# A change to a kernel

A Trainium2 kernel in raw Bass. Each change is traced through the code before it is run; then its result is given, and at the end why.

## The inputs

From the reference program:

~~~python
kernel_name = 'mk_flamingo_gated_d4_seqx_r8_8317c4'
~~~

The reference program's inputs, by name, type and shape:

~~~text
x: float32 [4, 256, 128]
ctx_1024: float32 [4, 256, 128]
mask_1x1xSxS2_ik1: int32 [1, 1, 256, 256]
g_xattn: float32 [4]
g_ffn: float32 [4]
L0_xattn_wq: float32 [128, 128]
L0_xattn_wk: float32 [128, 128]
L0_xattn_wv: float32 [128, 128]
L0_xattn_wo: float32 [128, 128]
L0_ffn_classifier_weight: float32 [40, 128]
L0_ffn_e_score_correction_bias: float32 [40]
L0_ffn_gate_up_proj: float32 [40, 128, 128]
L0_ffn_down_proj: float32 [32, 128, 64]
L1_xattn_Wq: float32 [128, 128]
L1_xattn_bq: float32 [128]
L1_xattn_Wk: float32 [128, 128]
L1_xattn_bk: float32 [128]
L1_xattn_Wv: float32 [128, 128]
L1_xattn_bv: float32 [128]
L1_xattn_Wo: float32 [128, 128]
L1_xattn_bo: float32 [128]
L1_ffn_gate_w: float32 [16, 128]
L1_ffn_w_gate_up: float32 [16, 128, 128]
L1_ffn_w_down: float32 [16, 64, 128]
L1_ffn_shared_w_gate: float32 [352, 128]
L1_ffn_shared_w_up: float32 [352, 128]
L1_ffn_shared_w_down: float32 [128, 352]
L1_ffn_shared_gate_w: float32 [1, 128]
L2_xattn_w_q: float32 [128, 128]
L2_xattn_w_kv: float32 [128, 16]
L2_xattn_w_o: float32 [128, 128]
L2_ffn_ws1: float32 [128, 128]
L2_ffn_bs1: float32 [128]
L2_ffn_ws2: float32 [128, 128]
L2_ffn_bs2: float32 [128]
L2_ffn_We1: float32 [31, 128, 128]
L2_ffn_Be1: float32 [31, 128]
L2_ffn_We2: float32 [31, 128, 128]
L2_ffn_Be2: float32 [31, 128]
L2_ffn_Wr: float32 [128, 31]
L2_ffn_br: float32 [31]
L3_xattn_wq: float32 [128, 128]
L3_xattn_bq: float32 [128]
L3_xattn_wk: float32 [128, 128]
L3_xattn_bk: float32 [128]
L3_xattn_wv: float32 [128, 128]
L3_xattn_bv: float32 [128]
L3_xattn_wo: float32 [128, 128]
L3_xattn_bo: float32 [128]
L3_ffn_Wg: float32 [128, 8]
L3_ffn_W1: float32 [8, 128, 256]
L3_ffn_b1: float32 [8, 256]
L3_ffn_W2: float32 [8, 256, 128]
L3_ffn_b2: float32 [8, 128]
~~~

## The kernel

This version passes the check below. Parts that the changes do not touch are left out, as marked.

~~~python
from contextlib import ExitStack
import numpy as np
import concourse.bass as bass
from concourse import mybir
B, S, D, H, HD = 4, 256, 128, 16, 8
N = B * S
P = 128
NT = N // P
TB = S // P
NHALF, HALF = 2, 512
HGRP = 4
KSLOTS = 3
# ... lines 13 to 28 left out
C_ID, C_DFT, C_INV, C_BLK, C_DPOS, C_IOTA, C_ID3, C_SGN, C_KB, C_BAND = 0, 128, 640, 1408, 1424, 1425, 1433, 1465, 1469, 1472
KB_COL = {1: 0, 2: 2, 3: 1}
WIDE = HGRP * P
BROWS = 2 * WIDE + 2 * P
C_ALL = C_BAND + TB * S
NW, WQ, WK = 4, S // 4, S // 2
# ... lines 35 to 37 left out
def build(nc, t, out):
# ... lines 39 to 41 left out
    with ctx:
# ... lines 43 to 48 left out
        xhi, xlo = sb("xhi", [P, N], f32r), sb("xlo", [P, N], f32r)
        wpair = sb("wpair", [P, 2, 2, GLU_COLS], f32r)
        wqpair = sb("wqpair", [P, 2, WIDE], f32r)
# ... lines 52 to 54 left out
        consts = sb("consts", [P, C_ALL])
# ... lines 56 to 72 left out
        brow = sb("brow", [P, BROWS], f32r)
        ones2 = sb("ones2", [P, HALF], f32r)
# ... lines 75 to 92 left out
        qst = sb("qst", [P, HGRP, N], f32r)
# ... lines 94 to 103 left out
        negmax = sb("negmax", [P, B, TB, H])
        nmpart = sb("nmpart", [P, 4 * B, TB, 2, HGRP], f32r)
# ... lines 106 to 123 left out
        act_first = [oT[:, 0:HALF], oT[:, HALF:N], kfull[:, 0, :], kfull[:, 1, :]]
        row_pair = wqpair[0:2 * EP, :, :]
# ... lines 126 to 131 left out
        umask = consts[:, C_DFT:C_DFT + B * TB * H * 9].rearrange("p (b q n) -> p b q n", b=B, q=TB)
        masked = consts[:, C_BAND:C_BAND + TB * S].bitcast(bf16).rearrange("p (j n) -> p j n", j=4)
# ... lines 134 to 149 left out
        key_hi = {1: qst[:, 0, :], 2: hid_hi[0:HD, 2:4, :].rearrange("p a n -> p (a n)"), 3: qst[:, 2, :]}
        key_lo = {1: qst[:, 1, :], 2: hid_lo[0:HD, 2:4, :].rearrange("p a n -> p (a n)"), 3: qst[:, 3, :]}
        brow_in = pT[0:2, 5:8, :].rearrange("p a n -> p (a n)")[:, 0:BROWS]
        PS = ctx.enter_context(nc.psum_tensor("PS", [P, 8, HALF], f32))
# ... lines 154 to 164 left out
        ln_xlo, wq_split = sem("ln_xlo"), sem("wq_split")
        masks_ready, vall_set, biased = (sem(n) for n in ("masks_ready", "vall_set", "biased"))
        ld_bias, bias_rows, ld_nat, ld_rest = sem("ld_bias"), sem("bias_rows"), sem("ld_nat"), sem("ld_rest")
        kv_mm, kv_hi, kv_rest, kv_out = sem("kv_mm"), sem("kv_hi"), sem("kv_rest"), sem("kv_out")
        k_saved = [None] + [sem(f"k_saved{L}") for L in range(1, 4)]
        v_in = sem("v_in")
# ... lines 171 to 179 stand in the diff
        emask_in, nmstep = sem("emask_in"), sem("nmstep")
        at_nmd = [sem(f"at_nmd{g}") for g in range(4)]
        rt = {n: sem("rt_" + n) for n in ("logits", "shift", "exp", "tab", "tr", "hi", "lo")}
# ... lines 183 to 192 left out
        before = [[sum(len(range(k, ROUTE[M]["ENT"], RING)) for M in range(L)) for k in range(RING)] for L in range(4)]
# ... lines 194 to 197 left out
                  len(range(BY_PE + (k - BY_PE) % RING, ROUTE[L]["ENT"], RING)) for k in range(RING)] for L in range(4)]
        loads_before = [[sum(loads[M][k] for M in range(L)) for k in range(RING)] for L in range(4)]
        U_BANK = (0, 1, 5, 7)
# ... lines 201 to 207 stand in the diff
        k_before = [sum(c[0] == "k" for c in chunks[:n]) for n in range(len(chunks) + 1)]
        keys_done = {1: 2, 3: 9, 2: 11}
        kz_full = {1: [64] * B, 2: [128] + [0] * (B - 1), 3: [192] + [128] * (B - 1)}
# ... lines 211 to 226 stand in the diff
                return PS[:, 2 + part, :]
            return PS[:, 3 if s > 1 and s % 2 == 1 and part == 0 else 6 + part, :]
        def output_bank(L, b, q):
# ... lines 230 to 250 left out
        def _(sp):
            sp.dma_start(x[:, :, :], t["x"]).then_inc(ld_x, 16)
            sp.dma_start(ctx_tok[:, :, :], t["ctx_tok"]).then_inc(ld_ctx, 16)
            sp.dma_start(brow_in, t["brow"]).then_inc(ld_bias, 16)
# ... lines 255 to 271 left out
            def flag_keys():
                sp.wait_ge(kz_set, 10)
                blocks = kz[:, :, :, :].rearrange("p s h n -> p (s h) n")
                for j in range(HGRP):
                    rows = slice(32 * j + SROWS, 32 * j + SROWS + 2)
                    sp.dma_start(blocks[rows, j:KSLOTS * H:HGRP, :].bitcast(f32),
                                 ones2[rows, 0:S].unsqueeze(1).broadcast_to([2, KSLOTS * HGRP, S]).bitcast(f32)).then_inc(kz_flag, 16)
# ... lines 279 to 282 left out
            def shift_windows():
# ... lines 284 to 286 left out
                for n in (1, 2):
                    first = P - WSTART[n]
                    sp.dma_start(win[0:first, :, n, :], win[P - first:P, :, 0, :]).then_inc(v_in, 16)
                    sp.dma_start(win[first:P, :, n, :], win[0:P - first, :, NW - 1, :]).then_inc(v_in, 16)
            def stack_keys(L, batches):
                sp.wait_ge(k_saved[L], 48)
                sp.wait_ge(at["st"], earlier(L)["st"] + max(0, H * (batches[0] - KSLOTS + 1)))
# ... lines 294 to 367 left out
            def attention(L):
                A, pre = at, earlier(L)
                for G in range(4 * B):
                    b, a = divmod(G, 4)
                    sp.wait_ge(A["nmc"], pre["nmc"] + G + 1)
                    for part in range(2):
                        rows = slice(SROWS + part, P, 32)
                        dst = qwin[rows, G, :] if L == 2 else qst[rows, a, b * S:(b + 1) * S]
                        sp.dma_start(dst.bitcast(f32), nmT[part * HGRP:(part + 1) * HGRP, a, :]).then_inc(at_nmd[a], 16)
# ... lines 377 to 394 left out
        def _(pool):
# ... lines 396 to 398 left out
            pool.memset(brow[:, :].bitcast(f32), 0.0).then_inc(set_pool, 1)
            pool.memset(ones2[:, :].bitcast(f32), 1.0).then_inc(set_pool, 1)
            def layer_norm(s):
                for part in range(len(ln_parts(s))):
                    pool.wait_ge(ln_var, ln_count(s, part))
                    c = slice(*ln_parts(s)[part])
                    pool.tensor_tensor(rstd[:, c], veps[:, c], mhalf[:, c], ALU.pow).then_inc(ln_rstd, 1)
            def split_weights(L, glu):
                M, n = mo[L], ROUTE[L]["ENT"]
                ups = 2 * P if glu else P
                def split(step, slot, pair, c, ready):
# ... lines 410 to 413 left out
                    pool.tensor_tensor(wpair[:, pair, 1, c], ring[:, slot, c], wpair[:, pair, 0, c].bitcast(f32),
                                       ALU.subtract).then_inc(ready, 1)
                def hidden_part(e, slot, full, first=False):
# ... lines 417 to 419 left out
                    split(max(2 * e, 1) if first else 2 * e, slot, slot % 2, slice(0, ups), M["wup"])
                def result_part(e, slot, last, first=False):
                    if not first:
                        pool.wait_ge(M["y"], 2 * e - 2 + UP_AHEAD)
                    split(2 * e + (2 if last else 3), slot, slot % 2, slice(ups, ups + P), M["wdown"])
# ... lines 425 to 429 left out
                for e in range(RING):
# ... lines 431 to 433 left out
                    if e == 0:
                        layer_norm(2 * L + 1)
# ... lines 436 to 452 left out
            def split_query_weights(L):
                pool.wait_ge(ld_out[L], 32 if L == 2 else 48)
                if L == 2:
# ... lines 456 to 462 stand in the diff
                                   ALU.subtract).then_inc(wq_split, 1)
            def split_maxima(L):
                for G in range(4 * B):
                    b, g = divmod(G, 4)
                    done = 4 * B * (L - 1) + G
                    nm, part = negmax[:, b, :, 4 * g:4 * g + 4], nmpart[:, G, :, :, :]
                    pool.wait_ge(at["mx"], earlier(L)["mx"] + (2 * G + 2 if L == 2 else 4 * G + 4))
                    if L > 1:
                        pool.wait_ge(at["nmt"], (L - 1) * adds["nmt"])
                    if L == 3:
                        pool.wait_ge(emask_in, G + 1)
                    pool.tensor_copy(part[:, :, 0, :], nm).then_inc(nmstep, 1)
                    pool.wait_ge(nmstep, done + 1)
                    pool.tensor_tensor(part[:, :, 1, :], nm, part[:, :, 0, :].bitcast(f32),
                                       ALU.subtract).then_inc(at["nmp"], 1)
                    pool.wait_ge(at["nmp"], done + 1)
            def output_bias(L):
                if L == 2:
                    return
                n = 0 if L == 1 else 2
                pool.wait_ge(ld_out[L], 48)
                pool.wait_ge(gate_ready, 1)
                pool.tensor_scalar(bo[L][:, :], bo[L][:, :], gtan[:, L:L + 1], None, ALU.mult).then_inc(biased, 1)
                pool.wait_ge(biased, n + 1)
                pool.wait_ge(ln_xn, NT * (2 * L + 1))
                pool.tensor_tensor(x[:, :, :], x[:, :, :], bo[L][:, :].unsqueeze(1).broadcast_to([P, NT, D]),
                                   ALU.add).then_inc(biased, 1)
            for L in range(1, 4):
                pool.memset(vall[L][:, :, :, 8:9], 1.0).then_inc(vall_set, 1)
            for L in range(1, 4):
                pool.memset(vflat[L][:, v_cols[L]:], 0.0).then_inc(vall_set, 1)
            pool.memset(kz[:, 0, 0:H // 2, :].bitcast(f32), 0.0).then_inc(kz_set, 1)
            pool.wait_ge(set_pool, 5)
            layer_norm(0)
            split_weights(0, True)
            for L in range(1, 4):
                split_query_weights(L)
                layer_norm(2 * L)
                output_bias(L)
                split_maxima(L)
                split_weights(L, L < 2)
        @block.tensor
        def _(pe):
            def keep_busy(bank, count):
                for _ in range(count):
                    pe.matmul(PS[:, bank, :], zerob[:, 0:P], zerob[:, :], start=True, stop=True, skip_group_check=True)
            def layer_norm(s, parts=(0, 1)):
                for part in parts:
                    a, z = ln_parts(s)[part]
                    pe.wait_ge(ln_xn, NT * s + z)
                    for k in range(z - a):
                        o = turned(s, part)[:, k * P:(k + 1) * P]
                        if s == 4:
                            o = turned(s, part)[:, k // 2 * S:(k // 2 + 1) * S].rearrange("p (n t q) -> p n t q", n=NW, t=TB)[:, :, k % 2, :]
                        mm = pe.transpose(o, xn[:, a + k, :], ident)
                    mm.then_inc(ln_tr, 1)
            def key_value(n):
# ... lines 520 to 525 left out
                if kind == "k":
                    pe.wait_ge(ld_att[L], 32)
                    mm = pe.matmul(o[0:wk[L].shape[1], :], wk[L][:, :], ctxT[:, hf * HALF:(hf + 1) * HALF], start=True,
                                   stop=False, skip_group_check=True)
                else:
# ... lines 531 to 533 left out
                    pe.matmul(o, ones2[:, 0:P], brow[:, r:r + P].unsqueeze(1).broadcast_to([P, 4, P]),
# ... lines 535 to 557 left out
            def autocorrelation():
# ... lines 559 to 561 left out
                def dft_tokens(src, bank, hf, done):
# ... lines 563 to 566 left out
                    mm.then_inc(done, 1)
                def project(src, bank, w, done):
                    for f in range(2):
# ... lines 570 to 572 left out
                        mm.then_inc(done, 1)
# ... lines 574 to 622 left out
            def route(L, part):
# ... lines 624 to 626 left out
                pe.wait_ge(ln_xlo, ln_count(2 * L + 1, part, 1))
# ... lines 628 to 760 left out
            def attention(L):
                A = at
                pre = earlier(L)
                def keys_of(b, h):
                    return kz[:, b % KSLOTS, h, :]
                def count_masked(b):
                    for q in range(TB):
                        for k in range(TB):
                            mm = pe.matmul(PS[:, U_BANK[b], q * H * 9:(q + 1) * H * 9],
# ... lines 770 to 789 stand in the diff
                    for b in range(2):
                        count_masked(b)
                layer_norm(2 * L, (0,))
# ... lines 793 to 797 left out
                for a in range(HGRP if L == 2 else HGRP - 1):
                    project_queries(0, a, 2 + a)
                if L == 3:
                    count_masked(3)
                    pe.wait_ge(A["ue"], 3)
                if L == 2:
                    layer_norm(4, (1,))
# ... lines 805 to 811 stand in the diff
                        pe.wait_ge(kz_in[b], kz_full[L][b])
                    if v >= 2:
                        pe.wait_ge(A["mx"], pre["mx"] + v - 1)
                    for q in range(TB):
                        mm = pe.matmul(PS[:, v % 2, q * S:(q + 1) * S],
                                       qst[:, h // HGRP, b * S + q * P:b * S + (q + 1) * P], keys_of(b, h),
                                       start=True, stop=True)
                    mm.then_inc(A["s"], 1)
                def window_maxima(v):
                    G, pair = divmod(v, 2)
                    b, n = divmod(G, NW)
                    if n == 0:
                        pe.wait_ge(A["qe"], pre["qe"] + HGRP * (b // 2) + 2 * pair + 2)
                    if v == 0:
                        pe.wait_ge(kz_in[0], kz_full[2][0])
                    if v >= 2:
                        pe.wait_ge(A["mx"], pre["mx"] + v - 1)
                    pe.matmul(PS[:, v % 2, :], identb[:, :], band_q[:, n, :].unsqueeze(1).broadcast_to([P, HGRP, WK]),
                              start=True, stop=False, skip_group_check=True)
                    pe.matmul(PS[:, v % 2, :], qwin[:, G, pair * P:(pair + 1) * P],
                              kz[:, 0, HGRP * b:HGRP * (b + 1), in_window(0, n)], start=False, stop=True,
                              skip_group_check=True).then_inc(A["s"], 1)
                def window_scores(w):
                    G, pair = divmod(w, 2)
                    b, n = divmod(G, NW)
                    if pair == 0:
                        pe.wait_ge(at_nmd[G % 4], 32 * (B * (L - 1) + G // 4 + 1))
                    if w >= 2:
                        pe.wait_ge(A["p"], pre["p"] + w - 1)
                    pe.matmul(PS[:, 2 + w % 2, :], identb[:, :], band_k[:, n, :].unsqueeze(1).broadcast_to([P, 2 * HGRP, WQ]),
                              start=True, stop=False, skip_group_check=True)
                    for jj in range(2):
                        mm = pe.matmul(PS[:, 2 + w % 2, jj * S:(jj + 1) * S], kz[:, 0, HGRP * b + 2 * pair + jj, in_window(0, n)],
                                       qwin[:, G, :], start=False, stop=(jj == 1), skip_group_check=True)
                    mm.then_inc(A["st"], 1)
                def window_values(pair):
                    b = pair // 2
                    pe.wait_ge(A["p"], pre["p"] + 4 * pair + 4)
# ... lines 850 to 856 stand in the diff
                        for j in range(HGRP):
                            mm = pe.matmul(PS[32 * j:32 * j + 32, 4 + n // 2, (n % 2) * S:(n % 2 + 1) * S],
                                           vflat[2][:, 9 * G:9 * G + 32], pT[:, (2 * G + j // 2) % 8, (j % 2) * S:(j % 2 + 1) * S],
                                           start=True, stop=True, skip_group_check=True)
                    mm.then_inc(A["pv"], 1)
                def turn_max(G):
                    pe.wait_ge(A["nmp"], pre["nmp"] + G + 1)
                    if G >= 1:
                        pe.wait_ge(A["nmc"], pre["nmc"] + G)
                    for q in range(TB):
                        mm = pe.transpose(PS[0:2 * HGRP, 6, q * P:(q + 1) * P],
                                          nmpart[:, G, q, :, :].bitcast(f32).rearrange("p a n -> p (a n)"), ident)
                    mm.then_inc(A["nmt"], 1)
                def shifted_scores(w):
                    b, h = divmod(w, H)
# ... lines 872 to 879 left out
                    for k in range(TB):
                        mm = pe.matmul(PS[:, 2 + w % 2, k * S:(k + 1) * S],
                                       keys_of(b, h)[:, k * P:(k + 1) * P], qst[:, h // HGRP, b * S:(b + 1) * S], start=(L == 1), stop=True,
                                       skip_group_check=True)
                    mm.then_inc(A["st"], 1)
                def weigh_values(b, g):
                    pe.wait_ge(A["p"], pre["p"] + H * b + 4 * g + 4)
                    if g == 0:
# ... lines 888 to 894 stand in the diff
                            v = 9 * ((TB * b + k) * H + h)
                            mm = pe.matmul(PS[32 * j:32 * j + 32, 4 + g // 2, (g % 2) * S:(g % 2 + 1) * S],
                                           vflat[L][:, v:v + 32], pT[:, (H * b + h) % 8, k * S:(k + 1) * S],
                                           start=(k == 0), stop=(k == TB - 1), skip_group_check=True)
                    mm.then_inc(A["pv"], 1)
                def turn_outputs(b, q, pair):
                    bank = output_bank(L, b, q)
                    if q == 0 and pair == 0:
                        pe.wait_ge(A["oe"], pre["oe"] + b + 1)
                    if bank == 3:
                        pe.wait_ge(A["p"], pre["p"] + adds_of[L]["p"])
# ... lines 906 to 912 stand in the diff
                        mm.then_inc(A["ot"], 1)
                def turn_normalised(part):
                    a, z = output_parts(L)[part]
                    pe.wait_ge(A["on"], pre["on"] + z)
                    if part == 0:
                        pe.wait_ge(A["mx"], pre["mx"] + adds_of[L]["mx"])
# ... lines 919 to 923 left out
                def project_outputs(part):
                    a, z = output_parts(L)[part]
                    pe.wait_ge(A["fin_e"], pre["fin_e"] + part + 1)
                    if z == NT:
                        pe.wait_ge(A["p"], pre["p"] + adds_of[L]["p"])
# ... lines 929 to 932 left out
                def loop():
                    for p in range(NU + LAG):
                        if p < NU:
                            max_scores(p)
# ... lines 937 to 947 stand in the diff
                            if w >= 5 and w % 4 == 1:
                                weigh_values(*divmod((w - 5) // 4, 4))
# ... lines 950 to 962 left out
                    layer_norm(2 * L + 1, (0,))
# ... lines 964 to 966 left out
                def window_loop():
                    for p in range(NUW + LAGW):
                        if p < NUW:
                            window_maxima(p)
                        if p in (2, 3, 5, 6):
                            a = (2, 3, 5, 6).index(p)
                            project_queries(1, a, 4 + a % 2)
# ... lines 974 to 976 left out
                        if w >= 0:
# ... lines 978 to 980 left out
                            if w in (14, 18, 22, 26, 29, 31):
                                for pair in range(2):
                                    turn_outputs(*divmod((14, 18, 22, 26, 29, 31).index(w), TB), pair)
# ... lines 984 to 1036 left out
        def _(act):
            def layer_norm(s, parts=(0, 1)):
                for part in parts:
                    act.wait_ge(ln_tr, ln_count(s, part, 1))
                    act.activation(xhi[:, columns(s, part)], turned(s, part), ACT.Copy).then_inc(ln_xhi, 1)
            def key_high(n):
# ... lines 1043 to 1045 left out
                act.activation(key_hi[L][:, hf * HALF:(hf + 1) * HALF], PS[0:rows, key_bank(n), :], ACT.Identity,
                               bias=consts[0:rows, col:col + 1]).then_inc(kv_hi, 1)
            def key_low(n):
# ... lines 1049 to 1051 left out
                act.activation(key_lo[L][:, hf * HALF:(hf + 1) * HALF], PS[0:rows, key_bank(n), :], ACT.Identity,
                               bias=consts[0:rows, col:col + 1]).then_inc(kv_out, 1)
            def values(n):
                kind, L, hf = chunks[n]
                act.wait_ge(kv_mm, n + 1)
                if L == 2:
                    act.activation(vall[2][:, :, 0, 0:HD].rearrange("p (b n) d -> p b n d", n=NW)[:, :, 0:NW:NW - 1, :],
                                   PS[:, 6 + n % 2, 0:NT * HD].rearrange("p (b t d) -> p b t d", b=B, d=HD),
                                   ACT.Copy).then_inc(kv_out, 1)
                else:
                    act.activation(vall[L][:, 4 * hf:4 * hf + 4, :, 0:HD],
                                   PS[:, 6 + n % 2, :].rearrange("p (t h d) -> p t h d", t=4, h=H),
                                   ACT.Copy).then_inc(kv_out, 1)
            def spread_picks():
                act.activation(pick.rearrange("k (e f) -> k e f", e=2 * BY_PE),
                               consts[0:2 * EP, C_ID3:C_ID3 + 2 * BY_PE].unsqueeze(2).broadcast_to([2 * EP, 2 * BY_PE, P // 2]),
                               ACT.Copy).then_inc(astep, 1)
# ... lines 1069 to 1080 left out
            def experts(L, glu):
# ... lines 1082 to 1096 left out
                def first_part(u, kept, first=False):
# ... lines 1098 to 1102 left out
                    act.activation(hid_hi[:, kept, :], PS[:, gate_bank(glu, kept), :], ACT.Copy).then_inc(M["hi"], 1)
# ... lines 1104 to 1110 left out
                for hf in range(NHALF):
                    act.wait_ge(rt["tr"], NHALF * L + hf + 1)
                    act.activation(rows_hi[:, hf, :], PS[0:EP, row_bank(L, hf), :], ACT.Copy).then_inc(rt["hi"], 1)
                for hf in range(NHALF):
                    act.wait_ge(rt["lo"], NHALF * L + hf + 1)
                    act.activation(gate_rows[:, hf, :], PS[0:EP, row_bank(L, hf), :], ACT.Copy).then_inc(rows_out, 1)
# ... lines 1117 to 1131 left out
                act.activation(yT[:, 0:HALF], PS[:, 0, :], ACT.Copy, scale=gtan[:, 4 + L:5 + L]).then_inc(y_out, 1)
                act.wait_ge(M["y"], UP_AHEAD + 2 * n)
                act.activation(yT[:, HALF:N], PS[:, 1, :], ACT.Copy, scale=gtan[:, 4 + L:5 + L]).then_inc(y_out, 1)
            def attention(L):
                A, sc = at, SCALE[L]
                pre = earlier(L)
                def take_masked(b):
# ... lines 1139 to 1147 stand in the diff
                    act.wait_ge(A["nmt"], pre["nmt"] + G + 1)
                    if L > 1 or b > 0:
                        act.wait_ge(at_nmd[g], 32 * (B * (L - 1) + b))
                    act.activation(nmT[:, g, :], PS[0:2 * HGRP, 6, 0:TB * P], ACT.Copy).then_inc(A["nmc"], 1)
                    if L == 3 and g == 3:
                        act.activation(emask[:, b, :, :], emask[:, b, :, :], ACT.Exp, scale=sc).then_inc(A["em"], 1)
                def take_normalised(part):
                    a, z = output_parts(L)[part]
                    act.wait_ge(A["fin_t"], pre["fin_t"] + part + 1)
                    act.activation(onT[:, a * P:z * P], PS[:, 0, 0:(z - a) * P], ACT.Copy).then_inc(A["fin_e"], 1)
                def take_outputs(b):
                    act.wait_ge(A["pv"], pre["pv"] + (2 if L == 2 else 4) * (b + 1))
# ... lines 1160 to 1162 left out
                    if L == 2:
                        o = o.rearrange("p (a n q) -> p n a q", a=TB * HGRP, n=NW)
                    act.activation(o, banks(4), ACT.Copy).then_inc(A["oe"], 1)
# ... lines 1166 to 1168 left out
                layer_norm(2 * L, (0,))
                if L == 3:
                    take_masked(2)
                for a in range(HGRP):
                    if L == 3 and a == HGRP - 1:
                        take_masked(3)
                    take_queries(0, a, 2 + a)
# ... lines 1176 to 1187 stand in the diff
                            take_normalised(0 if w == NU - LAG + 2 else 1)
                        exponentiate(w)
                    layer_norm(2 * L + 1, (0,))
                def window_loop():
                    for a in range(HGRP):
                        take_queries(1, a, 4 + a % 2)
                        if a % 2 == 1:
                            copy_max(a // 2)
                    copy_max(2)
                    for w in range(NUW):
                        if w % 2 == 0 and w // 2 + 3 < 4 * B:
                            copy_max(w // 2 + 3)
# ... lines 1200 to 1204 left out
                def exponentiate(w):
                    act.wait_ge(A["st"], pre["st"] + w + 1)
                    if w >= 8:
                        act.wait_ge(A["pv"], pre["pv"] + (w - 8) // 4 + 1)
# ... lines 1209 to 1211 left out
                if L == 2:
                    take_normalised(1)
                    layer_norm(5, (0,))
                    take_normalised(2)
                    layer_norm(5, (1,))
                else:
                    layer_norm(2 * L + 1, (1,))
# ... lines 1219 to 1222 left out
            def zero_keys(first, last):
                blocks = kz[:, 1:KSLOTS, :, :].rearrange("p s h n -> p (s h n)").rearrange("p (c a n) -> p c a n", a=2, n=HALF)
                for c in range(first, last):
                    act.activation(blocks[:, c, :, :], zerob[:, :].unsqueeze(1).broadcast_to([P, 2, HALF]),
                                   ACT.Copy).then_inc(kz_set, 1)
            act.dma_start(consts[:, 0:C_INV], t["consts"][:, 0:C_INV]).then_inc(ld_const, 16)
            act.dma_start(att_w0[:, :], t["att_w0"]).then_inc(ld_att[0], 16)
            act.dma_start(consts[:, C_INV:C_BAND], t["consts"][:, C_INV:]).then_inc(ld_rest, 16)
# ... lines 1231 to 1236 left out
            act.activation(dft_k[:, 0:HALF], PS[:, 0, :], ACT.Copy).then_inc(ac["kine"], 1)
            zero_keys(4, 6)
            act.wait_ge(ac["qin"], 1)
            act.activation(dft_q[:, 0:HALF], PS[:, 2, :], ACT.Copy).then_inc(ac["qine"], 1)
            zero_keys(6, 8)
            for f in range(2):
                act.wait_ge(ac["kfreq"], f + 1)
                act.activation(kfreq[:, f, :], PS[:, 4 + f, :], ACT.Copy).then_inc(ac["kfe"], 1)
            act.wait_ge(ac["z"], 1)
            act.activation(vo[:, :], banks(4), ACT.Copy).then_inc(ac["ze"], 1)
# ... lines 1247 to 1252 left out
            act.activation(vo[:, :], banks(4), ACT.Copy).then_inc(ac["voe"], 1)
# ... lines 1254 to 1256 left out
            act.activation(mixo, PS[:, 0, :], ACT.Copy).then_inc(ac["moe"], 1)
# ... lines 1258 to 1260 left out
            layer_norm(1)
# ... lines 1262 to 1265 left out
            for L in range(1, 4):
                attention(L)
                layer_norm(2 * L + 1, (2,))
# ... lines 1269 to 1271 left out
        def _(dve):
# ... lines 1273 to 1282 left out
            def ln_statistics(s, part):
                c = slice(*ln_parts(s)[part])
                tiles = range(*ln_parts(s)[part])
                run(dve.bn_stats(stats[:, i, :], x[:, i, :]) for i in tiles)
                run(dve.bn_aggr(mv[:, i, :], stats[:, i, :]) for i in tiles)
                dve.tensor_scalar(veps[:, c], mv[:, c, 1], LN_EPS, None, ALU.add).then_inc(ln_var, 1)
            def ln_apply(s, part):
                dve.wait_ge(ln_rstd, ln_count(s, part))
                for i in range(*ln_parts(s)[part]):
                    dve.tensor_scalar(xn[:, i, :], x[:, i, :], mv[:, i, 0:1], rstd[:, i:i + 1],
                                      ALU.subtract, ALU.mult).then_inc(ln_xn, 1)
            def ln_turned(s, parts=(0, 1)):
                for part in parts if s > 0 else ():
                    dve.wait_ge(ln_xhi, ln_count(s, part, 1))
                    c = columns(s, part)
                    dve.tensor_tensor(xlo[:, c], turned(s, part), xhi[:, c].bitcast(f32), ALU.subtract).then_inc(ln_xlo, 1)
            def layer_norm(s, add=None):
                for hf in range(NHALF):
                    if add:
# ... lines 1302 to 1307 stand in the diff
                    ln_turned(s, (0,))
                    ln_apply(s, 1)
                    if s == 1:
                        ln_turned(s, (1,))
                    return
                ln_statistics(s, 1)
                for hf in range(NHALF):
                    ln_apply(s, hf)
# ... lines 1316 to 1323 left out
            def add_half(hf, bank, g, ready, count):
                add_tiles(4 * hf, 4 * hf + 4, PS[:, bank, :], g, ready, count)
            def prepare_routing():
# ... lines 1327 to 1329 left out
                run(dve.tensor_tensor(wrpair[L][:, E[L]:2 * E[L]], wr[L][:, :], wrpair[L][:, 0:E[L]].bitcast(f32),
                                      ALU.subtract) for L in range(4))
            def autocorrelation():
                dve.memset(kz[:, 0, H // 2:H, :].bitcast(f32), 0.0).then_inc(kz_set, 1)
                dve.wait_ge(ld_x, 16)
                layer_norm(0)
# ... lines 1336 to 1339 left out
                dve.tensor_copy(dft_k[:, HALF:N], PS[:, 1, :]).then_inc(ac["kine"], 1)
# ... lines 1341 to 1343 left out
                dve.tensor_scalar(brow[0:2, :], brow_in, consts[0:2, C_SGN + 2:C_SGN + 3], None, ALU.mult).then_inc(bias_rows, 1)
                dve.wait_ge(bias_rows, 1)
                dve.scalar_tensor_tensor(out=brow[0:2, :], in0=brow_in, scalar=consts[0:2, C_SGN + 3:C_SGN + 4],
                                         in1=brow[0:2, :].bitcast(f32), op0=ALU.mult, op1=ALU.add).then_inc(bias_rows, 1)
                dve.wait_ge(ac["qin"], 2)
                dve.tensor_copy(dft_q[:, HALF:N], PS[:, 3, :]).then_inc(ac["qine"], 1)
# ... lines 1350 to 1356 left out
                dve.tensor_tensor(prod[:, 4, :], prod[:, 2, :], prod[:, 3, :], ALU.subtract).then_inc(ac["prod"], 1)
                dve.tensor_copy(eye[:, :], ident).then_inc(set_dve, 1)
                for L in (2, 3):
                    dve.tensor_copy(b2pair[L][:, 0, :], b2[L]).then_inc(set_dve, 1)
                    dve.wait_ge(set_dve, 2 * L)
                    dve.tensor_tensor(b2pair[L][:, 1, :], b2[L], b2pair[L][:, 0, :].bitcast(f32),
                                      ALU.subtract).then_inc(set_dve, 1)
                dve.tensor_copy(pick_one[:, :], consts[0:2 * EP, C_ID3:C_ID3 + EP]).then_inc(set_dve, 1)
# ... lines 1365 to 1371 left out
                dve.tensor_tensor(w0, top, corr8[:, :, 0:1].broadcast_to([P, B, TOPLAGS]), ALU.subtract).then_inc(ac["top"], 1)
# ... lines 1373 to 1390 left out
            def score(L, a, z):
# ... lines 1392 to 1402 left out
                if L > 0:
                    run(dve.max(top8[:, i, :], scores[:, i, 0:SM]) for i in range(a, z))
                    dve.tensor_tensor(shifted[:, a:z, 0:SM], scores[:, a:z, 0:SM],
                                      top8[:, a:z, 0:1].broadcast_to([P, z - a, SM]), ALU.subtract).then_inc(rt["shift"], 1)
# ... lines 1407 to 1411 left out
            def route(L):
# ... lines 1413 to 1422 left out
                if L == 0:
                    link(dve.tensor_reduce(rmax[:, :], shifted[:, :, 0:SM], AX.X, ALU.max))
                    dve.tensor_tensor(shifted[:, :, 0:SM], shifted[:, :, 0:SM],
                                      rmax[:, :].unsqueeze(2).broadcast_to([P, NT, SM]), ALU.subtract).then_inc(rt["shift"], 1)
# ... lines 1427 to 1472 left out
            def experts(L, glu):
                M, n = mo[L], ROUTE[L]["ENT"]
                for hf in range(NHALF):
                    dve.wait_ge(rt["hi"], NHALF * L + hf + 1)
                    dve.tensor_tensor(rows_lo[:, hf, :], PS[0:EP, row_bank(L, hf), :], rows_hi[:, hf, :].bitcast(f32),
                                      ALU.subtract).then_inc(rt["lo"], 1)
# ... lines 1479 to 1481 left out
                def unit(u, e, kept, gate):
# ... lines 1483 to 1500 left out
                    else:
                        dve.wait_ge(gate_in[gate[0]], gate[1])
                        row = gate_slot[gate[0]][:, hf * HALF:(hf + 1) * HALF]
# ... lines 1504 to 1506 left out
                def second_part(u, kept):
                    dve.wait_ge(M["hi"], u + 1)
                    dve.tensor_tensor(hid_lo[:, kept, :], PS[:, gate_bank(glu, kept), :], hid_hi[:, kept, :].bitcast(f32),
                                      ALU.subtract).then_inc(M["lo"], 1)
# ... lines 1511 to 1543 left out
                else:
                    link(dve.tensor_scalar(negfloor[:, :], negfloor[:, :], -3.0e37, 3.0e37, ALU.mult, ALU.add))
                    dve.tensor_scalar(negfloor[:, :], negfloor[:, :], -MASKED / SCALE[3], None, ALU.max).then_inc(masks_ready, 1)
# ... lines 1547 to 1556 stand in the diff
                if L == 2:
                    ln_turned(4, (1,))
                def normalise(b, q):
# ... lines 1560 to 1570 left out
                for v in range(NUW if L == 2 else 0):
                    G, pair = divmod(v, 2)
                    b, n = divmod(G, NW)
                    dve.wait_ge(A["s"], pre["s"] + v + 1)
                    dve.tensor_reduce(negmax[:, b, pair, HGRP * n:HGRP * (n + 1)],
                                      PS[:, v % 2, :].rearrange("p (j k) -> p j k", j=HGRP), AX.X, ALU.max,
                                      negate=True).then_inc(A["mx"], 1)
                    if v in (3, 4, 6, 7):
                        a = (3, 4, 6, 7).index(v)
                        finish_queries(1, a, 4 + a % 2)
                    if v in (25, 29):
                        normalise(0, (25, 29).index(v))
# ... lines 1583 to 1585 left out
                for v in range(0 if L == 2 else NU):
                    b, h = divmod(v, H)
                    dve.wait_ge(A["s"], pre["s"] + v + 1)
                    if L == 1:
                        dve.tensor_reduce(negmax[:, b, :, h], PS[:, v % 2, :].rearrange("p (q k) -> p q k", q=TB),
                                          AX.X, ALU.max, negate=True).then_inc(A["mx"], 1)
                    else:
                        if v >= 2:
                            dve.wait_ge(A["mx"], pre["mx"] + v - 1)
                        for q in range(TB):
                            ins = dve.tensor_tensor_reduce(masked[:, v % 2 * 2 + q, :], PS[:, v % 2, q * S:(q + 1) * S],
                                                           negq[:, q, :], -1.0, negfloor[:, q:q + 1], ALU.add, ALU.min,
                                                           negmax[:, b, q, h:h + 1])
                        ins.then_inc(A["mx"], 1)
                    if L == 3 and h % HGRP == HGRP - 1:
                        dve.wait_ge(A["mx"], pre["mx"] + v + 1)
# ... lines 1602 to 1614 stand in the diff
                    dve.wait_ge(biased, 2 if L == 1 else 4)
                s = 2 * L + 1
                def add_output(part):
                    add_tiles(*output_parts(L)[part], projected(L, part), L, A["fin"], pre["fin"] + part + 1)
                    ln_statistics(s, part)
# ... lines 1620 to 1623 left out
                if L == 2:
                    add_output(0)
                    normalise(B - 2, 1)
                    ln_apply(s, 0)
# ... lines 1628 to 1631 left out
                    ln_turned(s, (0,))
                    for part in (1, 2):
                        ln_apply(s, part)
                    score_first()
                    ln_turned(s, (1,))
                    ln_turned(s, (2,))
                    flag(L, 0, 4)
                else:
                    normalise(B - 2, 1)
                    add_output(0)
                    ln_apply(s, 0)
                    add_output(1)
                    ln_apply(s, 1)
                    ln_turned(s, (0,))
                    for q in range(TB):
                        normalise(B - 1, q)
                    ln_turned(s, (1,))
# ... lines 1649 to 1651 left out
                    ln_apply(s, 2)
                    flag(L, 2, 4)
                    ln_turned(s, (2,))
            autocorrelation()
            layer_norm(1, lambda hf: add_half(hf, 4 + hf, 0, ac["out"], hf + 1))
# ... lines 1657 to 1689 left out
    part, own = np.divmod(np.arange(WQ), 32)
# ... lines 1691 to 1723 left out
    for L, (wq, wk, wv, wo) in att.items():
# ... lines 1725 to 1733 left out
    for L in range(4):
# ... lines 1735 to 1772 left out
~~~

## The check

Each version is built for the chip and then run in the instruction-level simulator with its race detector on. The run must end, and the outputs must be finite and agree with the reference within bounds. A version can fail by a data race, a semaphore race, a deadlock, NaN or inf, wrong values, a read of memory that it has not written, or a refusal by the build. The simulator fills memory that was never written with NaN and refuses most reads of bytes that still belong to an earlier tile. The race detector takes semaphore waits and drains, with what follows from them, as order. Queue order serves between TensorE's matmuls and transposes, except in the row-tile case below; on another engine it does not order a compute instruction's write after an earlier compute instruction's read, whatever the distance. It also counts as data races, when nothing orders them, two engines on one PSUM bank and 32-partition quadrant, reads included; two matmuls from different row tiles of one tiling mode into one bank and quadrant; and two Pool instructions in which different Q7 cores both read or both write the same 16 partitions, the cores being counted from each operand's start partition. A wait on an engine's compute instruction covers its earlier compute instructions. Most reads of SBUF or PSUM bytes last written under another tensor's name are refused, padding included.

## Change 1, to the kernel above

~~~diff
--- before.py
+++ after.py
@@ -171,9 +171,9 @@
         kz_set, kz_flag, kz_in = sem("kz_set"), sem("kz_flag"), [sem(f"kz_in{b}") for b in range(B)]
         ac = {n: sem("ac_" + n) for n in ("kin", "kine", "kfreq", "kfe", "qin", "qine", "qfreq", "prod", "corr", "top",
                                           "exp", "mix", "mo", "moe", "z", "ze", "vo", "voe", "out")}
-        adds = dict(q=8, qt=8, qe=8, s=B * H, mx=B * H, nmp=4 * B, nmt=4 * B, nmc=4 * B,
+        adds = dict(q=12, qt=12, qe=12, s=B * H, mx=B * H, nmp=4 * B, nmt=4 * B, nmc=4 * B,
                     st=B * H, p=B * H, pv=4 * B, oe=B, ot=TB * B, on=TB * B, fin_t=3, fin_e=3, fin=3)
-        adds_of = {1: adds, 2: dict(adds, s=2 * B * NW, mx=2 * B * NW, st=2 * B * NW, p=2 * B * NW, pv=2 * B), 3: adds}
+        adds_of = {1: adds, 2: dict(adds, q=8, qt=8, qe=8, s=2 * B * NW, mx=2 * B * NW, st=2 * B * NW, p=2 * B * NW, pv=2 * B), 3: adds}
         def earlier(L):
             return {n: sum(adds_of[M][n] for M in range(1, L)) for n in adds}
         at = {n: sem(f"at_{n}") for n in (*adds, "u", "ue", "em")}
@@ -201,7 +201,7 @@
         LAG = 10
         NU = B * H
         NUW, LAGW = 2 * B * NW, 10
-        Q_AT = (12, 16, 20, 24)
+        Q_AT = (16, 20, 24, 28)
         chunks = ([("k", 1, 0), ("k", 1, 1)] + [("v", L, hf) for L in (1, 3) for hf in range(NHALF)]
                   + [("v", 2, 0), ("k", 3, 0), ("k", 3, 1), ("k", 2, 0), ("k", 2, 1)])
         KV_MIX, KV_LN, KV_V2 = 2, 7, 6
@@ -211,16 +211,18 @@
         def in_window(b, n):
             return slice(b * S + WSTART[n], b * S + WSTART[n] + WK)
         qwin = qst[:, :, :].rearrange("p a n -> p (a n)").rearrange("p (g n) -> p g n", g=4 * B)
-        def queries(L, hf, a):
-            return qwin[:, 8 * hf:8 * hf + 8, a * WQ:(a + 1) * WQ] if L == 2 else qst[:, a, hf * HALF:(hf + 1) * HALF]
+        def queries(L, part, a):
+            return qwin[:, 8 * part:8 * part + 8, a * WQ:(a + 1) * WQ] if L == 2 else qst[:, a, columns(2 * L, part)]
         def ln_parts(s):
-            return ((0, 4), (4, 6), (6, 8)) if s in (3, 5, 7) else ((0, 4), (4, 8))
+            return ((0, 4), (4, 6), (6, 8)) if s in (3, 5, 7) else ((0, 2), (2, 4), (4, 8)) if s in (2, 6) else ((0, 4), (4, 8))
         def ln_count(s, part, first=0):
             return sum(len(ln_parts(M)) for M in range(first, s)) + part + 1
         def columns(s, part):
             a, z = ln_parts(s)[part]
             return slice(a * P, z * P)
         def turned(s, part):
+            if s in (2, 6):
+                return PS[:, 7, :] if part == 2 else PS[:, 6, part * 2 * P:(part + 1) * 2 * P]
             if len(ln_parts(s)) == 3:
                 return PS[:, 1, :] if part == 0 else PS[:, 5 if s == 5 and part == 2 else 4, (part - 1) * 2 * P:part * 2 * P]
             if s == 1:
@@ -456,7 +458,7 @@
                     pool.wait_ge(k_saved[2], 48)
                 pool.wait_ge(mo[L - 1]["lo"], 2 * ROUTE[L - 1]["ENT"])
                 if L > 1:
-                    pool.wait_ge(at["q"], (L - 1) * adds["q"])
+                    pool.wait_ge(at["q"], earlier(L)["q"])
                 pool.tensor_copy(wqpair[:, 0, :], wq[L][:, :]).then_inc(wq_split, 1)
                 pool.wait_ge(wq_split, 2 * L - 1)
                 pool.tensor_tensor(wqpair[:, 1, :], wq[L][:, :], wqpair[:, 0, :].bitcast(f32),
@@ -770,20 +772,21 @@
                                            maskedT[:, k, q * P:(q + 1) * P], vall[3][:, TB * b + k, :, :],
                                            start=(k == 0), stop=(k == TB - 1))
                     mm.then_inc(A["u"], 1)
-                def project_queries(hf, a, bank):
-                    c, w = slice(hf * HALF, (hf + 1) * HALF), wqpair[:, :, a * P:(a + 1) * P]
+                def project_queries(part, a, bank):
+                    c, w = columns(2 * L, part), wqpair[:, :, a * P:(a + 1) * P]
+                    o = PS[:, bank, 0:c.stop - c.start]
                     if a == 0:
-                        pe.wait_ge(ln_xlo, ln_count(2 * L, hf, 1))
-                    if hf == 0 and a == 0:
+                        pe.wait_ge(ln_xlo, ln_count(2 * L, part, 1))
+                    if part == 0 and a == 0:
                         pe.wait_ge(wq_split, 2 * L)
-                    if hf == 1:
-                        pe.wait_ge(A["qe"], pre["qe"] + (a + 3 if L == 2 else a + 4))
-                    pe.matmul(PS[:, bank, :], w[:, 0, :], xhi[:, c], start=True, stop=False)
-                    pe.matmul(PS[:, bank, :], w[:, 0, :], xlo[:, c], start=False, stop=False)
-                    mm = pe.matmul(PS[:, bank, :], w[:, 1, :], xhi[:, c], start=False, stop=(L == 2))
+                    if part > 0:
+                        pe.wait_ge(A["qe"], pre["qe"] + (a + 3 if L == 2 else a + 1 if part == 1 else 2 * HGRP + a))
+                    pe.matmul(o, w[:, 0, :], xhi[:, c], start=True, stop=False)
+                    pe.matmul(o, w[:, 0, :], xlo[:, c], start=False, stop=False)
+                    mm = pe.matmul(o, w[:, 1, :], xhi[:, c], start=False, stop=(L == 2))
                     if L != 2:
                         r = (L // 2) * WIDE + a * P
-                        mm = pe.matmul(PS[:, bank, :], brow[:, r:r + P], ones2[:, :], start=False, stop=True)
+                        mm = pe.matmul(o, brow[:, r:r + P], ones2[:, 0:c.stop - c.start], start=False, stop=True)
                     mm.then_inc(A["q"], 1)
                 if L == 3:
                     pe.wait_ge(masks_ready, 1)
@@ -805,7 +808,7 @@
                 def max_scores(v):
                     b, h = divmod(v, H)
                     if h % HGRP == 0:
-                        pe.wait_ge(A["qe"], pre["qe"] + HGRP * (b // 2) + h // HGRP + 1)
+                        pe.wait_ge(A["qe"], pre["qe"] + HGRP * min(b, 2) + h // HGRP + 1)
                     if L == 1 and v == 0:
                         pe.wait_ge(kz_flag, 64)
                     if h == 0:
@@ -850,7 +853,7 @@
                     if b > 0:
                         pe.wait_ge(A["oe"], pre["oe"] + b)
                     elif pair == 0:
-                        pe.wait_ge(A["qe"], pre["qe"] + adds["qe"])
+                        pe.wait_ge(A["qe"], pre["qe"] + adds_of[L]["qe"])
                         pe.wait_ge(v_in, 64)
                     for G in (2 * pair, 2 * pair + 1):
                         n = G % NW
@@ -888,7 +891,7 @@
                         if b > 0:
                             pe.wait_ge(A["oe"], pre["oe"] + b)
                         else:
-                            pe.wait_ge(A["qe"], pre["qe"] + HGRP)
+                            pe.wait_ge(A["qe"], pre["qe"] + 2 * HGRP)
                     for k in range(TB):
                         for j in range(4):
                             h = 4 * g + j
@@ -906,7 +909,7 @@
                     elif pair == 0 and b + q > 0:
                         pe.wait_ge(A["on"], pre["on"] + TB * b + q)
                     elif pair == 0:
-                        pe.wait_ge(A["qe"], pre["qe"] + adds["qe"])
+                        pe.wait_ge(A["qe"], pre["qe"] + adds_of[L]["qe"])
                     for g in (2 * pair, 2 * pair + 1):
                         mm = pe.transpose(PS[:, bank, g * P:(g + 1) * P], oT[:, g * S + q * P:g * S + (q + 1) * P], ident)
                     if pair == 1:
@@ -937,11 +940,15 @@
                         if p == 1:
                             project_queries(0, HGRP - 1, 2 + HGRP - 1)
                         if p == 2:
+                            layer_norm(2 * L, (1,))
+                        if 4 <= p < 4 + HGRP:
+                            project_queries(1, p - 4, p - 2)
+                        if p == LAG:
                             if L == 3:
                                 pe.wait_ge(A["ue"], B)
-                            layer_norm(2 * L, (1,))
+                            layer_norm(2 * L, (2,))
                         if p in Q_AT:
-                            project_queries(1, Q_AT.index(p), 7)
+                            project_queries(2, Q_AT.index(p), 7)
                         w = p - LAG
                         if w >= 0:
                             shifted_scores(w)
@@ -1139,9 +1146,9 @@
                     act.wait_ge(A["u"], b + 1)
                     act.activation(umask[:, b, :, :], PS[:, U_BANK[b], 0:TB * H * 9].rearrange("p (q n) -> p q n", q=TB),
                                    ACT.Copy).then_inc(A["ue"], 1)
-                def take_queries(hf, a, bank):
-                    act.wait_ge(A["q"], pre["q"] + HGRP * hf + a + 1)
-                    act.activation(queries(L, hf, a), PS[:, bank, :], ACT.Copy,
+                def take_queries(part, a, bank):
+                    act.wait_ge(A["q"], pre["q"] + HGRP * part + a + 1)
+                    act.activation(queries(L, part, a), PS[:, bank, 0:columns(2 * L, part).stop - columns(2 * L, part).start], ACT.Copy,
                                    scale=consts[:, C_SGN:C_SGN + 1]).then_inc(A["qt"], 1)
                 def copy_max(G):
                     b, g = divmod(G, 4)
@@ -1176,12 +1183,17 @@
                 layer_norm(2 * L, (1,))
                 act.activation(warm[:, :], gates[:, 0:1], ACT.Exp).then_inc(astep, 1)
                 def loop():
-                    copy_max(0)
+                    for a in range(HGRP):
+                        take_queries(1, a, 2 + a)
+                        if a == 1:
+                            copy_max(0)
                     for w in range(NU):
                         if w % 4 == 0 and (w + 4) // 4 < 4 * B:
                             copy_max((w + 4) // 4)
+                        if w == 0:
+                            layer_norm(2 * L, (2,))
                         if w + LAG in Q_AT:
-                            take_queries(1, Q_AT.index(w + LAG), 7)
+                            take_queries(2, Q_AT.index(w + LAG), 7)
                         if w >= H + 3 and w % H == 3:
                             take_outputs(w // H - 1)
                         if w in (NU - LAG + 2, NU - LAG + 5):
@@ -1302,6 +1314,13 @@
                         add(hf)
                     if hf == 0:
                         ln_statistics(s, 0)
+                    if hf == 0 and s in (2, 6):
+                        ln_statistics(s, 1)
+                        ln_apply(s, 0)
+                if s in (2, 6):
+                    ln_turned(s, (0,))
+                    ln_apply(s, 1)
+                    return
                 if s > 0:
                     ln_apply(s, 0)
                     ln_statistics(s, 1)
@@ -1547,10 +1566,11 @@
             maskq_f = pT[:, 7, 0:TB * S].rearrange("p (k n) -> p k n", k=TB)
             def attention(L):
                 A, pre = at, earlier(L)
-                def finish_queries(hf, a, bank):
-                    dst = queries(L, hf, a)
-                    dve.wait_ge(A["qt"], pre["qt"] + HGRP * hf + a + 1)
-                    dve.scalar_tensor_tensor(out=dst, in0=PS[:, bank, :], scalar=consts[:, C_SGN + 1:C_SGN + 2],
+                def finish_queries(part, a, bank):
+                    dst = queries(L, part, a)
+                    dve.wait_ge(A["qt"], pre["qt"] + HGRP * part + a + 1)
+                    dve.scalar_tensor_tensor(out=dst, in0=PS[:, bank, 0:columns(2 * L, part).stop - columns(2 * L, part).start],
+                                             scalar=consts[:, C_SGN + 1:C_SGN + 2],
                                              in1=dst.bitcast(f32), op0=ALU.mult, op1=ALU.add).then_inc(A["qe"], 1)
                 for a in range(HGRP if L == 2 else 1):
                     finish_queries(0, a, 2 + a)
@@ -1602,13 +1622,20 @@
                         c = slice(h - 3, h + 1)
                         dve.tensor_scalar(emask[:, b, :, c], negmax[:, b, :, c], MASKED / SCALE[3], 0.0, ALU.add,
                                           ALU.min).then_inc(emask_in, 1)
-                    if v in (1, 5, 7):
-                        a = 1 + (1, 5, 7).index(v)
+                    if v in (1, 2, 4):
+                        a = 1 + (1, 2, 4).index(v)
                         finish_queries(0, a, 2 + a)
+                    if v == 3:
+                        ln_turned(2 * L, (1,))
+                        ln_statistics(2 * L, 2)
+                    if 5 <= v < 5 + HGRP:
+                        finish_queries(1, v - 5, v - 3)
                     if v == 9:
-                        ln_turned(2 * L, (1,))
+                        ln_apply(2 * L, 2)
+                    if v == 13:
+                        ln_turned(2 * L, (2,))
                     if v - 2 in Q_AT:
-                        finish_queries(1, Q_AT.index(v - 2), 7)
+                        finish_queries(2, Q_AT.index(v - 2), 7)
                     if v >= LAG + H and (v - LAG) % H in (7, 11):
                         normalise((v - LAG) // H - 1, (v - LAG) % H // 11)
                 if L != 2:
~~~

### Trace

1. The diff, hunk by hunk.
   - `adds` gives q/qt/qe 12 for L=1 and L=3; `adds_of[2]` keeps 8.
   - `Q_AT` moves from 12..24 to 16..28.
   - `queries` uses `columns(2 * L, part)` and `ln_parts` gives s=2,6 three parts: tiles 0-2, 2-4, 4-8. `turned` puts parts 0 and 1 in bank 6 (256 columns each) and part 2 in bank 7.
   - Pool `split_query_weights` waits on `earlier(L)["q"]`.
   - `project_queries` takes a part, a narrower output and new `qe` waits.
   - `max_scores`, `window_values`, `weigh_values` and `turn_outputs` get new `qe` thresholds.
   - The PE loop transposes part 1 at p=2, projects part 1 at p=4..7 into banks 2..5, transposes part 2 at p=10, and projects part 2 at `Q_AT` into bank 7.
   - ACT `take_queries` is narrowed. Its loop takes part 1 first, with `copy_max(0)` after a=1, and copies part 2's `xhi` at w=0.
   - DVE `layer_norm` for s=2,6 applies only parts 0 and 1, then returns.
   - DVE `finish_queries` is narrowed. Its v loop finishes part 0 at v=1,2,4, turns part 1 and takes part 2's statistics at v=3, finishes part 1 at v=5..8, applies part 2 at v=9, turns it at v=13, and finishes it at v=18,22,26,30.

2. Counts. For L=1 `qe` gets 4 + 4 + 4 = 12, matching `adds`. `earlier(2)["q"]` = 12 and `earlier(3)["q"]` = 12 + 8 = 20. `window_values` and `turn_outputs` now read `adds_of[L]["qe"]`, which is 8 for L=2. The counts agree.

3. Columns. Part 0 holds tokens 0..255, which is batch 0; part 1 is batch 1; part 2 is batches 2 and 3. `HGRP * min(b, 2) + h // HGRP + 1` asks for 1..4, 5..8 and 9..12. DVE finishes in that order, so each batch's wait covers its own block of `qst`.

4. Bank reuse by part 1. Could PE overwrite banks 2..5 before DVE reads them? `project_queries(1, a, 2 + a)` waits for `qe` >= a + 1, which is part 0's finish of that same bank. At p=7 it needs 4, posted at v=4, reached once p=4 has issued. Banks are protected here.

5. `shifted_scores(0)` writes bank 2 at p=10. Does it follow `finish_queries(1, 0, 2)` at v=5? `max_scores(10)` waits for `mx` >= 9, the reduce of v=8, which DVE issues after v=5; a wait on an engine's compute instruction covers its earlier compute instructions. Bank 3 at p=11 is covered likewise.

6. First trips of the part 1 chain, L=1. PE p=2 transposes part 1 once `ln_xn` reaches 16 + 4 = 20, supplied by `ln_apply(s, 0)` and `ln_apply(s, 1)`. ACT copies `xhi`; DVE at v=3 makes `xlo`; PE p=4 projects a=0. ACT takes (1,0) and (1,1), so `qt` reaches 6. DVE passes v=5 (needs 5), and `qt` at 6 meets the `qt` wait of v=6 (needs 6). None of these waits blocks.

7. ACT's next instruction group is `copy_max(0)`, ahead of `take_queries(1, 2, 4)`. It runs `act.wait_ge(A["nmt"], pre["nmt"] + G + 1)`, so `nmt` >= 1. Only PE's `turn_max(0)` posts that, after `pe.wait_ge(A["nmp"], pre["nmp"] + G + 1)`. The exact trip that calls `turn_max(0)` lies in omitted lines, but wherever it is, it needs `nmp` >= 1.

8. What does Pool need before it posts `nmp`? The only increment is in `split_maxima`. Pool's main loop is `split_query_weights(L)`, `layer_norm(2 * L)`, `output_bias(L)`, `split_maxima(L)`. `layer_norm(2)` now has three parts; the third needs `ln_var` from `ln_statistics(2 * L, 2)` at v=3, which DVE reaches. `output_bias(1)` does not return early (that is only L == 2) and contains `pool.wait_ge(ln_xn, NT * (2 * L + 1))`, which is 8 * 3 = 24.

9. Who brings `ln_xn` to 24? `ln_apply` posts one per tile. Norms 0 and 1 give 16. For s=2 the new `layer_norm` applies tiles 0-2 and 2-4, giving 20, then returns. Tiles 4..7 come only from `if v == 9: ln_apply(2 * L, 2)`. In the version before, the whole of s=2 was applied before the attention loop, so Pool's wait was independent of that loop; now it depends on trip v=9.

10. Can DVE reach v=9? At v=7, `finish_queries(1, 2, 4)` waits for `qt` >= 4 + 2 + 1 = 7. `qt` stands at 6: four from part 0 and two from part 1. The seventh is in `take_queries(1, 2, 4)`, which ACT issues after `copy_max(0)`. The chain is: DVE v=7 waits for ACT's seventh `qt`; ACT waits for `nmt` 1; PE's `turn_max(0)` waits for `nmp` 1; Pool waits at `ln_xn` 24; DVE posts that at v=9. It is a closed cycle.

11. Could something break the cycle? `nmp` has no other producer, `ln_xn` is posted by `ln_apply` alone, and Pool's `output_bias` wait precedes `split_maxima` in its own stream. The Trainium skill's PSUM page says the ScalarE, VectorE and GpSimdE queues are strict FIFO, so ACT cannot pull `take_queries(1, 2, 4)` in front of `copy_max(0)`, nor Pool its maxima in front of the bias. No count or timing matters; the cycle holds on every schedule.

12. Remaining places, briefly. Bank 6 parts 0 and 1 are disjoint columns; part 1's transpose at p=2 could meet an engine reading part 0 in the same bank, but DVE's `ln_turned(s, (0,))` precedes the reduce of v=0, and `max_scores(2)` waits for `mx` >= 1, so the order exists. `ones2[:, 0:256]` is legal and written by Pool's memset. The part 2 trips are never reached.

13. Weighing: no earlier race is found in the printed lines, while the cycle of steps 7 to 10 is certain in the first attention layer. The forecast is a hang, with DVE at v=7, ACT in `copy_max(0)`, PE without its maxima or the `mx` counts, and Pool in `output_bias(1)`.

Verdict before the run: it deadlocks (chance of passing: 3 in 100).

### Result

The version deadlocked.

~~~text
DeadlockException: Deadlock detected!
simulate(): machine quiescent with 60 timeline(s) still parked — deadlock:
  core 0 I-199: parked on SemWait { wait: SyncWait { sync_type: semaphore, id: 174, ant_name: Some("at_nmc"), wait_mode: sem_ge_imm, wait_value: Some(1), wait_reg: None }, receive_overhead_ns: 0 }
  core 0 I-2243: parked on SemWait { wait: SyncWait { sync_type: semaphore, id: 172, ant_name: Some("at_nmp"), wait_mode: sem_ge_imm, wait_value: Some(1), wait_reg: None }, receive_overhead_ns: 29 }
  core 0 I-5647: parked on SemWait { wait: SyncWait { sync_type: semaphore, id: 173, ant_name: Some("at_nmt"), wait_mode: sem_ge_imm, wait_value: Some(
~~~

## Trying a fix

Steps 7 to 10 found it: `at_nmc` 1 (I-199) is SP, `at_nmp` 1 (I-2243) `turn_max(0)`, `at_nmt` (I-5647, value cut off) `copy_max(0)`. Applying part 2 at v=3, before every part 1 finish, supplies Pool's 24 without moving `output_bias`.

~~~diff
--- before.py
+++ after.py
@@ -1629,8 +1629,7 @@
                         ln_turned(2 * L, (1,))
                         ln_statistics(2 * L, 2)
+                        ln_apply(2 * L, 2)
                     if 5 <= v < 5 + HGRP:
                         finish_queries(1, v - 5, v - 3)
-                    if v == 9:
-                        ln_apply(2 * L, 2)
                     if v == 13:
                         ln_turned(2 * L, (2,))
~~~

At v=3 the new apply waits only for Pool's `rstd` of part 2, which needs only the `ln_var` just posted. `ln_xn` then reaches 24 before v=7, so `output_bias(1)` and `split_maxima` proceed and the maxima free ACT. Counts and the order of norm parts stay. The remaining risk is a race in the part 2 trips, which the first run never reached, or a stall in a left-out PE line; a pass is more likely than not. Chance of passing: 68 in 100.

The patched version passed the check.

The run confirms that the waits no longer close a cycle and that nothing hidden behind them fails the check; the patched version was not run on a chip. The patch cures the fault. It gives up the late place of `ln_apply(2 * L, 2)` at `v == 9`, so DVE now waits for Pool's part 2 `rstd` inside trip 3. Pool's order is another place to mend: `output_bias(L)` after `split_maxima(L)`, untested.

## Why change 1 failed

A wait for a count closes a cycle when the post that it still lacks lies, on an in-order engine, behind work that the waiting engine has yet to release. This follows from the queue rule of step 11 and the program order of Pool, ACT and DVE. Before the change, `layer_norm` applied all of norm 2 ahead of the loop. By the Trainium skill's page on hangs, unsatisfiable waits hang a chip too; not run.

The trace in hindsight. The forecast was right, by the right cause: steps 8 to 10 decide it, and they hold. Step 7 rests on left-out lines for the trip of `turn_max(0)`, and says so. DVE's stop at the `qt` wait of v=7 in steps 10 and 13 is likely only: if that trip comes before p = 7, DVE stops first at a wait for scores, in a shorter cycle of DVE, PE and Pool. That DVE cannot reach v=9 holds either way. The printed part of the message shows the waits of SP, PE and ACT, not those of Pool and DVE; the pass of the patched version, which moves only the part 2 apply, bears out that Pool lacked the `ln_xn` counts owed at `v == 9`, but does not show where DVE stopped. Step 12 named no second fault, and the run that reached the part 2 trips showed none.

To carry over. When part of a producer's work moves from before a loop into a late trip of it, check every wait for a count that the moved work posts: an in-order engine stopped there may owe the loop something earlier.
